# Group normalisation, four-head self-attention, output projection and residual add per image

A Trainium2 kernel in raw Bass, and a series of changes to it. Each change is traced through the code, then its result is given.

The kernel is raw per-engine code: SP issues most DMAs, PE does every matmul and transpose, ACT evacuates PSUM and takes exponentials, and DVE and the pool engine form low fp16 parts, maxima, statistics and residuals. Each image has 32 slots (four heads, two query halves, four key steps), and every engine walks the same slot loop after its own prologue. In a slot PE computes scores into one of two `st` tiles, row maxima for a later unit into `mx0` or `mx1`, at most one side job from `JOBS` in the bank `gen`, and the weighted values of four slots earlier into `pv`. Counting semaphores order the engines: `s_gen_full` tells ACT that a job is written, `bank_empty` makes PE wait until the previous job has left `gen`, and `s_mx_full` and `s_mx_free` pass the maxima banks between PE and DVE. A prologue computes image 0's normalisation, its first projections and its first maxima before the slots begin.

## The kernel

This version passes the check below.

~~~python
from contextlib import ExitStack
import concourse.bass as bass
from concourse import mybir
F32 = mybir.dt.float32
F16 = mybir.dt.float16
ALU = mybir.AluOpType
ACT = mybir.ActivationFunctionType
AX = mybir.AxisListType
def attention_block(nc, x, gn_w, gn_b, wq, bq, wk, bk, wv, bv, wp, bp, out):
    B, C, IH, IW = x.shape
    HW = IH * IW
    P = 128
    HEADS = 4
    D = C // HEADS
    GROUP = C // 32
    CT = C // P
    NK = HW // P
    HALF = HW // 2
    QT = HALF // P
    UNITS = HEADS * 2
    SPU = 4
    CPS = NK // SPU
    SLOTS = UNITS * SPU
    TOTAL = B * SLOTS
    LAG = 4
    TAIL = LAG + 9
    MX_AHEAD = 6
    MXJ = 2 * QT + 1
    PR = 8
    PB = 3
    PV = D + 1
    EPS = 1e-5
    Z_SCALE = 512.0
    W_SCALE = 1024.0
    QKV_SCALE = 32.0
    M_SCALE = QKV_SCALE * QKV_SCALE
    O_SCALE = 128.0
    P_LOG = 8.317766166719343
    SM_SCALE = D ** -0.5
    x_v = x.rearrange("b (t p) h w -> b p t (h w)", p=P)
    out_v = out.rearrange("b (t p) h w -> b p t (h w)", p=P)
    JOBS = {0: ("k", 1, 1, 0), 1: ("y", 0, 0, -1), 2: ("q", 1, 1, 0), 3: ("y", 1, 0, -1), 4: ("mean", 0, 0, 1),
            5: ("o", 1, 1, -1), 7: ("y", 0, 1, -1), 8: ("var", 0, 0, 1), 9: ("y", 1, 1, -1), 10: ("v", 1, 0, 0),
            12: ("v", 1, 1, 0), 14: ("o", 0, 0, 0), 17: ("k", 0, 0, 1), 18: ("k", 0, 1, 1), 19: ("q", 0, 0, 1),
            20: ("q", 0, 1, 1), 21: ("o", 0, 1, 0), 23: ("v", 0, 0, 1), 25: ("v", 0, 1, 1), 27: ("k", 1, 0, 1),
            28: ("q", 1, 0, 1), 29: ("o", 1, 0, 0)}
    TAIL_JOBS = {0: ("y", 0, 0, -1), 2: ("y", 1, 0, -1), 4: ("o", 1, 1, -1), 5: ("y", 0, 1, -1), 6: ("y", 1, 1, -1)}
    FIRST_JOBS = [("q", 0, 0), ("k", 0, 0), ("k", 0, 1), ("q", 0, 1), ("k", 1, 0), ("q", 1, 0)]
    FIRST_IMAGE = {4: ("v", 0, 1, 0), 6: ("mean", 0, 0, 1)}
    MAX_AFTER = ((), (), ((0, 0), (0, 1)), ((0, 2), (0, 3)), ((0, 4), (0, 5)), ((0, 6), (0, 7)))
    WARM = 6
    LONG = ("k", "q", "v", "y")
    ctx = ExitStack()
    with ctx:
        def sb(name, shape, dt=F32):
            return ctx.enter_context(nc.sbuf_tensor(name, shape, dt))
        def sem(name):
            return ctx.enter_context(nc.semaphore(name))
        ident = sb("ident", [P, P])
        group_avg = sb("group_avg", [P, P])
        w_in = {n: sb(f"w_in_{n}", [P, CT, C]) for n in "kqvp"}
        w_hi = {n: sb(f"w_hi_{n}", [P, CT, C], F16) for n in "kqvp"}
        w_lo = {n: sb(f"w_lo_{n}", [P, CT, C], F16) for n in "kqvp"}
        vec_rows = sb("vec_rows", [6 * CT, P])
        vec_cols = sb("vec_cols", [P, 6 * CT])
        vec = {n: vec_cols[:, CT * m:CT * (m + 1)] for m, n in enumerate(("gn_w", "gn_b", "k", "q", "v", "p"))}
        bias_s = {n: sb(f"bias_s_{n}", [P, CT]) for n in "kq"}
        beta_z = sb("beta_z", [P, CT])
        bv_o = sb("bv_o", [P, CT])
        xin = sb("xin", [P, CT, HW])
        bn = sb("bn", [P, CT, 2, 6])
        mv = sb("mv", [P, CT, 2])
        gmean = sb("gmean", [P, CT])
        dev = sb("dev", [P, CT])
        dev2 = sb("dev2", [P, CT])
        gvar = sb("gvar", [P, CT])
        veps = sb("veps", [P, CT])
        expo = sb("expo", [P, CT])
        eps = sb("eps", [P, CT])
        first_use = sb("first_use", [P, CT])
        rstd = sb("rstd", [P, CT])
        rstd_g = sb("rstd_g", [P, CT])
        z_a = sb("z_a", [P, CT])
        z_m = sb("z_m", [P, CT])
        z_b = sb("z_b", [P, CT])
        z_hi = sb("z_hi", [P, CT, HW], F16)
        z_lo = sb("z_lo", [P, CT, HW], F16)
        e32 = {n: sb(f"e32_{n}", [P, 2, HALF]) for n in "kq"}
        kq_hi = {n: sb(f"st_hi_{n}", [P, HW], F16) for n in "kq"}
        kq_lo = {n: sb(f"st_lo_{n}", [P, HW], F16) for n in "kq"}
        k_both = sb("k_both", [P, HEADS, HW], F16)
        q_twice = sb("q_twice", [P, HEADS, HW], F16)
        k_one = sb("k_one", [D + 1, HEADS, HW], F16)
        q_max = sb("q_max", [D + 1, HEADS, HW], F16)
        v_hi = sb("v_hi", [P, CT, NK, 2, PV], F16)
        v_lo = sb("v_lo", [P, CT, NK, 2, D], F16)
        mx8 = sb("mx8", [P, 2, QT, 2])
        mx4 = sb("mx4", [P, 2, QT])
        shift_row = sb("shift_row", [QT, 2, P], F16)
        p32 = sb("p32", [P, PB, CPS * HALF])
        p_hi = sb("p_hi", [P, PR, CPS, HALF], F16)
        p_lo = sb("p_lo", [P, PR, CPS, HALF], F16)
        rden = sb("rden", [P, 2, QT])
        o32 = sb("o32", [P, 2, QT, P])
        oT_hi = sb("oT_hi", [P, CT, HW], F16)
        oT_lo = sb("oT_lo", [P, CT, HW], F16)
        y32 = sb("y32", [P, CT, HW])
        xres = sb("xres", [P, CT, HW])
        def pb(name, n=1):
            return ctx.enter_context(nc.psum_tensor(name, [P, 512 * n], F32))
        st = [pb("st0", 2), pb("st1", 2)]
        mxb = [pb("mx0"), pb("mx1")]
        pv = pb("pv")
        gen = pb("gen")
        weight_banks = [st[1][:, 0:512], st[1][:, 512:1024], mxb[0], mxb[1]]
        first_banks = [st[0][:, 0:512], st[0][:, 512:1024], st[1][:, 0:512], st[1][:, 512:1024],
                       st[0][:, 0:512], st[0][:, 512:1024]]
        pv_v = pv[:, 0:QT * PV].rearrange("p (t n) -> p t n", n=PV)
        s_w = {n: sem(f"s_w_{n}") for n in "kqvp"}
        s_vec = sem("s_vec")
        s_xin = [sem(f"s_xin{t}") for t in range(CT)]
        s_x0 = [[sem(f"s_x0_{t}{j}") for j in range(2)] for t in range(CT)]
        s_xres = sem("s_xres")
        s_const = sem("s_const")
        s_cfill = sem("s_cfill")
        s_vecT = sem("s_vecT")
        s_cols = sem("s_cols")
        s_col_sc = sem("s_col_sc")
        s_wT = sem("s_wT")
        s_whi = sem("s_whi")
        s_wlo = sem("s_wlo")
        s_mv = sem("s_mv")
        s_gmean = sem("s_gmean")
        s_dev = sem("s_dev")
        s_gvar = sem("s_gvar")
        s_za = sem("s_za")
        s_zhi = sem("s_zhi")
        s_zlo = [sem(f"s_zlo{t}") for t in range(CT)]
        s_rstd = sem("s_rstd")
        s_z0_32 = sem("s_z0_32")
        s_z0_hi = sem("s_z0_hi")
        s_z0_lo = sem("s_z0_lo")
        s_gen_full = sem("s_gen_full")
        s_e32 = {n: sem(f"s_e32_{n}") for n in "kq"}
        s_hi = {n: sem(f"s_hi_{n}") for n in "kqvo"}
        s_lo = {n: sem(f"s_lo_{n}") for n in "kqvo"}
        s_dup = {n: sem(f"s_dup_{n}") for n in "kq"}
        s_first = [sem(f"s_first{h}") for h in range(2)]
        s_first_q1 = sem("s_first_q1")
        s_mx_full = sem("s_mx_full")
        s_mx_free = sem("s_mx_free")
        s_shift = sem("s_shift")
        s_shift_dma = sem("s_shift_dma")
        s_st = sem("s_st")
        s_exp = sem("s_exp")
        s_plo_dve = sem("s_plo_dve")
        s_plo_pool = sem("s_plo_pool")
        s_pv = sem("s_pv")
        s_o32 = sem("s_o32")
        s_y = sem("s_y")
        s_yx = sem("s_yx")
        s_out = sem("s_out")
        s_ones = sem("s_ones")
        block = ctx.enter_context(nc.Block())
        def wait(eng, s, v):
            if v > 0:
                eng.wait_ge(s, v)
        def place(G):
            return divmod(G, SLOTS)
        def job_at(G):
            b, g = place(G)
            table = TAIL_JOBS if b == B else {**JOBS, **FIRST_IMAGE} if b == 0 else JOBS
            if G < 0 or g not in table:
                return None
            kind, i, j, rel = table[g]
            return (kind, i, j, b + rel) if 0 <= b + rel < B else None
        def tail_bank(G):
            return st[0][:, 0:512] if G == TOTAL + max(TAIL_JOBS) else gen
        def nth(i, j, b):
            return 4 * b + 2 * i + j
        def slot_of(G):
            return G if 0 <= G < TOTAL else None
        def maxima_at(G):
            U, n = divmod(G + MX_AHEAD, SPU)
            return (U, 2 * n) if U < B * UNITS else None
        def mx_part(U, j):
            return (j % QT, j // QT) if U < 2 else (j // 2, j % 2)
        def shift_at(G):
            return (G + 2) // SPU if G % SPU == 2 and (G + 2) // SPU < B * UNITS else None
        def long_at(G):
            todo = job_at(G)
            return todo is not None and todo[0] in LONG
        def unit(U):
            b, u = divmod(U, UNITS)
            return b, 2 * (u // 4) + u % 2, (u // 2) % 2
        def lo_on_dve(G):
            return G % 2 == 0
        def wait_p_lo(eng, G):
            wait(eng, s_plo_dve if lo_on_dve(G) else s_plo_pool, G // 2 + 1)
        def halves(j):
            return slice(j * HALF, (j + 1) * HALF)
        def v_rows(tile, i, j):
            return tile[:, i, 4 * j:4 * j + 4, :, 0:D].rearrange("p c h d -> p (c h) d")
        def p_full(G):
            tile = st[G % 2][:, :] if lo_on_dve(G) else p32[:, G // 2 % PB, :]
            return tile.rearrange("p (c n) -> p c n", n=HALF)
        def then_drain(eng, ins):
            eng.drain()
        def about_group_mean(eng, b):
            wait(eng, s_gmean, b + 1)
            wait(eng, s_mv, b + 1)
            then_drain(eng, eng.tensor_tensor(dev[:, :], mv[:, :, 0], gmean[:, :], ALU.subtract))
            then_drain(eng, eng.tensor_tensor(dev[:, :], dev[:, :], dev[:, :], ALU.mult))
            eng.tensor_tensor(dev2[:, :], dev[:, :], mv[:, :, 1], ALU.add).then_inc(s_dev, 1)
        def z_low(eng, b, t):
            wait(eng, s_zhi, CT * (b - 1) + t + 1)
            eng.tensor_tensor(z_lo[:, t, :], xin[:, t, :], z_hi[:, t, :], ALU.subtract).then_inc(s_zlo[t], 1)
        def wait_z(eng, b, j=1):
            if b == 0:
                wait(eng, s_z0_lo, CT * (j + 1))
            else:
                for t in range(CT):
                    wait(eng, s_zlo[t], b)
        def low_kq(eng, kind, i, j, b):
            wait(eng, s_hi[kind], nth(i, j, b) + 1)
            eng.tensor_tensor(kq_lo[kind][:, halves(j)], e32[kind][:, j, :], kq_hi[kind][:, halves(j)],
                              ALU.subtract).then_inc(s_lo[kind], 1)
        @block.sync
        def _(sp):
            for t in range(CT):
                for j in range(2):
                    sp.dma_start(xin[:, t, halves(j)], x_v[0, :, t, halves(j)]).then_inc(s_x0[t][j], 16)
            for n, w in (("q", wq), ("k", wk), ("v", wv), ("p", wp)):
                sp.dma_start(w_in[n][:, :, :], w.rearrange("(t p) c -> p t c", p=P)).then_inc(s_w[n], 16)
            def load_next(b, t):
                wait_z(sp, b - 1)
                sp.dma_start(xin[:, t, :], x_v[b, :, t, :]).then_inc(s_xin[t], 16)
            def dup(n, p, b, h, signal):
                wait(sp, (s_lo if n == "k" else s_hi)[n], nth(p, 1, b) + 1)
                top, second = (k_both, kq_lo[n]) if n == "k" else (q_twice, kq_hi[n])
                rows = slice(h * D, (h + 1) * D)
                sp.dma_start(top[0:D, 2 * p + h, :], kq_hi[n][rows, :]).then_inc(signal, 16)
                sp.dma_start(top[D:P, 2 * p + h, :], second[rows, :]).then_inc(signal, 16)
            def dup_low(n, p, b, signal):
                wait(sp, s_lo[n], nth(p, 1, b) + 1)
                dst, src = (k_one, kq_hi[n]) if n == "k" else (q_max, kq_lo[n])
                for h in range(2):
                    sp.dma_start(dst[0:D, 2 * p + h, :], src[h * D:(h + 1) * D, :]).then_inc(signal, 16)
            def dup_all(n, p, b):
                for h in range(2):
                    dup(n, p, b, h, s_dup[n])
                dup_low(n, p, b, s_dup[n])
            def shift_to_row(U):
                _, head, half = unit(U)
                wait(sp, s_mx_free, MXJ * (U + 1))
                sp.dma_start(q_max[D:D + 1, head, halves(half)], shift_row[:, U % 2, :]).then_inc(s_shift_dma, 16)
            def store(b, j):
                for i in range(CT):
                    wait(sp, s_yx, 4 * b + 2 * j + i + 1)
                    sp.dma_start(out_v[b, :, i, halves(j)], y32[:, i, halves(j)]).then_inc(s_out, 16)
            def slot(G):
                b, g = place(G)
                U = shift_at(G)
                if U is not None:
                    shift_to_row(U)
                if g == 2 and b < B:
                    dup_all("k", 1, b)
                if g == 4 and b < B:
                    dup_all("q", 1, b)
                if b > 0 and g == (5 if b < B else 3):
                    store(b - 1, 0)
                if b > 0 and g == (11 if b < B else 7):
                    store(b - 1, 1)
                if g in (17, 18) and b + 2 < B:
                    load_next(b + 2, g - 17)
                if g == 27 and b < B:
                    wait(sp, s_yx, 4 * b)
                    sp.dma_start(xres[:, :, :], x_v[b]).then_inc(s_xres, 16)
                if g == 21 and b + 1 < B:
                    dup_all("k", 0, b + 1)
                if g == 22 and b + 1 < B:
                    dup_all("q", 0, b + 1)
            def first_twice(h, j):
                wait(sp, s_hi["q"], j + 1)
                for rows in (slice(0, D), slice(D, P)):
                    sp.dma_start(q_twice[rows, h, halves(j)], kq_hi["q"][h * D:(h + 1) * D, halves(j)])\
                      .then_inc(s_first_q1 if j else s_first[h], 16)
            def first_low(h, j):
                wait(sp, s_lo["q"], j + 1)
                sp.dma_start(q_max[0:D, h, halves(j)], kq_lo["q"][h * D:(h + 1) * D, halves(j)])\
                  .then_inc(s_first_q1 if j else s_first[h], 16)
            def first_keys(h):
                rows = slice(h * D, (h + 1) * D)
                wait(sp, s_hi["k"], 2)
                sp.dma_start(k_both[0:D, h, :], kq_hi["k"][rows, :]).then_inc(s_first[h], 16)
                sp.dma_start(k_one[0:D, h, :], kq_hi["k"][rows, :]).then_inc(s_first[h], 16)
                wait(sp, s_lo["k"], 2)
                sp.dma_start(k_both[D:P, h, :], kq_lo["k"][rows, :]).then_inc(s_first[h], 16)
            for h in range(2):
                first_twice(h, 0)
            for h in range(2):
                first_keys(h)
                first_low(h, 0)
            shift_to_row(0)
            for t in range(CT):
                load_next(1, t)
            for h in range(2):
                first_twice(h, 1)
                first_low(h, 1)
            for signal in s_first:
                sp.wait_ge(signal, 16 * 6)
            sp.sem_inc(s_dup["k"], 16 * 6)
            sp.wait_ge(s_first_q1, 16 * 6)
            sp.sem_inc(s_dup["q"], 16 * 6)
            for G in range(TOTAL + TAIL):
                slot(G)
            sp.wait_ge(s_out, 16 * 4 * B)
        @block.tensor
        def _(pe):
            held = []
            def bank_empty():
                if not held:
                    return
                kind, i, j, b = held.pop()
                if kind in "kq":
                    wait(pe, s_e32[kind], nth(i, j, b) + 1)
                elif kind in "vo":
                    wait(pe, s_lo[kind], nth(i, j, b) + 1)
                elif kind == "y":
                    wait(pe, s_y, 4 * b + i + 2 * j + 1)
                else:
                    wait(pe, {"mean": s_gmean, "var": s_gvar}[kind], b + 1)
            def parts(dst, lhs, rhs, first=True):
                for t in range(CT):
                    (lh, ll), (rh, rl) = lhs(t), rhs(t)
                    for n, (a, c) in enumerate(((lh, rh), (lh, rl), (ll, rh))):
                        yield nc.tensor.matmul(dst, a, c, start=first and t == 0 and n == 0,
                                               stop=t == CT - 1 and n == 2, skip_group_check=True)
            def job(kind, i, j, b, bank=gen):
                if kind in "kqv":
                    wait_z(pe, b, j)
                if kind == "mean":
                    wait(pe, s_mv, b + 1)
                if kind == "var":
                    wait(pe, s_dev, b + 1)
                if kind == "o":
                    wait(pe, s_o32, UNITS * b + 4 * i + 2 * j + 2)
                if kind == "y":
                    wait(pe, s_lo["o"], nth(1, j, b) + 1)
                if bank is gen:
                    bank_empty()
                half = halves(j)
                o = slice(i * P, (i + 1) * P)
                if kind in "kq":
                    for mm in parts(bank[:, :], lambda t: (w_hi[kind][:, t, o], w_lo[kind][:, t, o]),
                                    lambda t: (z_hi[:, t, half], z_lo[:, t, half])):
                        last = mm
                if kind == "v":
                    for c in range(4):
                        k = slice((4 * j + c) * P, (4 * j + c + 1) * P)
                        for mm in parts(bank[:, c * P:(c + 1) * P], lambda t: (z_hi[:, t, k], z_lo[:, t, k]),
                                        lambda t: (w_hi["v"][:, t, o], w_lo["v"][:, t, o]), first=c == 0):
                            last = mm
                if kind == "y":
                    for mm in parts(bank[:, :], lambda t: (w_hi["p"][:, t, o], w_lo["p"][:, t, o]),
                                    lambda t: (oT_hi[:, t, half], oT_lo[:, t, half])):
                        last = mm
                if kind == "o":
                    for q in range(QT):
                        last = nc.tensor.transpose(bank[:, q * P:(q + 1) * P], o32[:, j, q, :], ident[:, :])
                if kind == "mean":
                    last = nc.tensor.matmul(bank[:, 0:CT], group_avg[:, :], mv[:, :, 0], start=True, stop=True)
                if kind == "var":
                    last = nc.tensor.matmul(bank[:, 0:CT], group_avg[:, :], dev2[:, :], start=True, stop=True)
                last.then_inc(s_gen_full, 1)
                if bank is gen:
                    held.append((kind, i, j, b))
            def maximum(U, j):
                _, head, half = unit(U)
                wait(pe, s_mx_free, MXJ * U + j - 1)
                tile, part = mx_part(U, j)
                q = half * HALF + tile * P
                nc.tensor.matmul(mxb[(MXJ * U + j) % 2][:, :], q_twice[:, head, q:q + P], k_both[:, head, halves(part)],
                                 start=True, stop=True).then_inc(s_mx_full, 1)
            def shift_transpose(U):
                n = MXJ * U + MXJ - 1
                wait(pe, s_mx_free, n - 1)
                wait(pe, s_shift, U + 1)
                nc.tensor.transpose(mxb[n % 2][0:QT, 0:P], mx4[:, U % 2, :], ident[:, :]).then_inc(s_mx_full, 1)
            def scores(G):
                U, s = divmod(G, SPU)
                _, head, half = unit(U)
                q = halves(half)
                if s == 0:
                    wait(pe, s_shift_dma, 16 * (U + 1))
                if lo_on_dve(G) and G > 1:
                    wait_p_lo(pe, G - 2)
                else:
                    wait(pe, s_exp, G - 1)
                for c in range(CPS):
                    k = slice((CPS * s + c) * P, (CPS * s + c + 1) * P)
                    dst = st[G % 2][:, c * HALF:(c + 1) * HALF]
                    nc.tensor.matmul(dst, k_both[:, head, k], q_twice[:, head, q], start=True, stop=False)
                    last = nc.tensor.matmul(dst, k_one[:, head, k], q_max[:, head, q], start=False, stop=True)
                last.then_inc(s_st, 1)
            def weigh(G):
                U, s = divmod(G, SPU)
                b, head, _ = unit(U)
                wait_p_lo(pe, G)
                if s == 0:
                    wait(pe, s_o32, U)
                if U % 4 == 0 and s % 2 == 0:
                    wait(pe, s_lo["v"], U // 2 + 1 + s // 2)
                for c in range(CPS):
                    k = CPS * s + c
                    vh, vl = v_hi[:, head // 2, k, head % 2, :], v_lo[:, head // 2, k, head % 2, :]
                    for q in range(QT):
                        qs = slice(q * P, (q + 1) * P)
                        hi, lo = p_hi[:, G % PR, c, qs], p_lo[:, G % PR, c, qs]
                        nc.tensor.matmul(pv_v[:, q, :], hi, vh, start=k == 0 and q == 0,
                                         stop=False, skip_group_check=True)
                        nc.tensor.matmul(pv_v[:, q, 0:D], hi, vl, start=False, stop=False, skip_group_check=True)
                        last = nc.tensor.matmul(pv_v[:, q, :], lo, vh, start=False,
                                                stop=k == NK - 1, skip_group_check=True)
                last.then_inc(s_pv, 1)
            def slot(G):
                if G < TOTAL:
                    scores(G)
                done, top, todo, old = shift_at(G), maxima_at(G), job_at(G), slot_of(G - LAG)
                early = done is not None and long_at(G)
                if early:
                    job(*todo)
                if done is not None:
                    shift_transpose(done)
                if top:
                    U, n = top
                    if n == 0 and (U % 4 == 0 or U == 2):
                        for kind in "kq":
                            wait(pe, s_dup[kind], 16 * 6 * (U // 4 + 1))
                    if (U, n) == (1, 4):
                        pe.wait_ge(s_first[1], 16 * 6)
                    maximum(U, n)
                if todo and not early:
                    job(*todo, tail_bank(G))
                if early and old is not None:
                    weigh(old)
                if top:
                    maximum(U, n + 1)
                if old is not None and not early:
                    weigh(old)
            def transpose_weights(m, n):
                pe.wait_ge(s_w[n], 16)
                for t in range(CT):
                    for o in range(CT):
                        last = nc.tensor.transpose(weight_banks[m][:, t * C + o * P:t * C + (o + 1) * P],
                                                   w_in[n][:, o, t * P:(t + 1) * P], ident[:, :])
                last.then_inc(s_wT, 1)
            def first_maximum(U, j):
                half, rows = halves(j // QT), slice(U * D, (U + 1) * D)
                wait(pe, s_hi["q"], 1)
                wait(pe, s_hi["k"], j // QT + 1)
                wait(pe, s_mx_free, MXJ * U + j - 1)
                q = j % QT * P
                nc.tensor.matmul(mxb[(MXJ * U + j) % 2][:, :], kq_hi["q"][rows, q:q + P], kq_hi["k"][rows, half],
                                 start=True, stop=True).then_inc(s_mx_full, 1)
            pe.wait_ge(s_const, 2)
            pe.wait_ge(s_vec, 16 * 6)
            nc.tensor.transpose(pv[:, 0:6 * CT], vec_rows[:, :], ident[0:6 * CT, 0:6 * CT]).then_inc(s_vecT, 1)
            job("mean", 0, 0, 0)
            transpose_weights(0, "q")
            job("var", 0, 0, 0)
            for m, n in ((1, "k"), (2, "v"), (3, "p")):
                transpose_weights(m, n)
            pe.wait_ge(s_cols, 1)
            for n in range(WARM):
                nc.tensor.matmul(pv[:, 0:P], ident[:, :], group_avg[:, :], start=True, stop=True)
            for n, ((kind, i, j), bank) in enumerate(zip(FIRST_JOBS, first_banks)):
                pe.wait_ge(s_wlo, {"q": 1, "k": 2, "v": 3}[kind])
                if n >= 4:
                    pe.wait_ge(*((s_e32["q"], 1), (s_e32["k"], 1))[n - 4])
                job(kind, i, j, 0, bank)
                if n == 2:
                    pe.wait_ge(s_wlo, 4)
                for U, j in MAX_AFTER[n]:
                    first_maximum(U, j)
                if n == 5:
                    shift_transpose(0)
            for j in range(2):
                first_maximum(1, j)
            job("v", 0, 0, 0)
            for j in range(2, 4):
                first_maximum(1, j)
            pe.wait_ge(s_e32["k"], 3)
            pe.wait_ge(s_e32["q"], 3)
            pe.wait_ge(s_first[0], 16 * 6)
            pe.wait_ge(s_ones, 2)
            for G in range(TOTAL + TAIL):
                slot(G)
        @block.scalar
        def _(act):
            filled = [0]
            for m, a in enumerate((gn_w, gn_b, bk, bq, bv, bp)):
                act.dma_start(vec_rows[CT * m:CT * (m + 1), :], a.rearrange("(t p) -> t p", p=P)).then_inc(s_vec, 16)
            act.wait_ge(s_const, 2)
            nc.scalar.activation(first_use[:, :], eps[:, :], ACT.Exp)
            def bank_full():
                filled[0] += 1
                act.wait_ge(s_gen_full, filled[0])
            def job(kind, i, j, b, bank=gen):
                bank_full()
                if kind in "kq":
                    wait(act, s_lo[kind], nth(i, j, b) - 1)
                    nc.scalar.activation(e32[kind][:, j, :], bank[:, :], ACT.Identity, bias=bias_s[kind][:, i:i + 1],
                                         scale=QKV_SCALE / (Z_SCALE * W_SCALE)).then_inc(s_e32[kind], 1)
                if kind == "v":
                    nc.scalar.activation(v_rows(v_hi, i, j), bank[:, :].rearrange("p (n d) -> p n d", d=D), ACT.Copy,
                                         scale=QKV_SCALE / (Z_SCALE * W_SCALE)).then_inc(s_hi["v"], 1)
                if kind == "o":
                    nc.scalar.activation(oT_hi[:, i, halves(j)], bank[:, :], ACT.Identity, bias=bv_o[:, i:i + 1])\
                      .then_inc(s_hi["o"], 1)
                if kind == "y":
                    wait(act, s_out, 64 * b)
                    nc.scalar.activation(y32[:, i, halves(j)], bank[:, :], ACT.Identity,
                                         bias=vec["p"][:, i:i + 1], scale=1.0 / (O_SCALE * W_SCALE)).then_inc(s_y, 1)
                if kind == "mean":
                    nc.scalar.activation(gmean[:, :], bank[:, 0:CT], ACT.Copy).then_inc(s_gmean, 1)
                if kind == "var":
                    nc.scalar.activation(gvar[:, :], bank[:, 0:CT], ACT.Copy).then_inc(s_gvar, 1)
            def exponent(G):
                scores = st[G % 2][:, :].rearrange("p (c n) -> p c n", n=HALF)
                wait(act, s_st, G + 1)
                wait(act, s_pv, G + 1 - PR)
                nc.scalar.activation(p_hi[:, G % PR, :, :], scores, ACT.Exp, scale=SM_SCALE / M_SCALE)
                if not lo_on_dve(G) and G >= 2 * PB:
                    wait_p_lo(act, G - 2 * PB)
                nc.scalar.activation(p_full(G), scores, ACT.Exp, scale=SM_SCALE / M_SCALE).then_inc(s_exp, 1)
            def slot(G):
                b, g = place(G)
                if G < TOTAL:
                    exponent(G)
                todo = job_at(G)
                if todo:
                    job(*todo, tail_bank(G))
                if g in (13, 14) and b + 1 < B:
                    z_high(b + 1, g - 13)
            def z_high(b, t):
                wait(act, s_za, b + 1)
                for dst in (z_hi, xin):
                    last = nc.scalar.activation(dst[:, t, :], xin[:, t, :], ACT.Identity, bias=z_b[:, t:t + 1],
                                                scale=z_a[:, t:t + 1])
                last.then_inc(s_zhi, 1)
            def split_weights(m):
                act.wait_ge(s_wT, m + 1)
                nc.scalar.activation(w_hi["qkvp"[m]][:, :, :], weight_banks[m].rearrange("p (t o) -> p t o", t=CT),
                                     ACT.Copy, scale=W_SCALE).then_inc(s_whi, 1)
            job("mean", 0, 0, 0)
            split_weights(0)
            job("var", 0, 0, 0)
            split_weights(1)
            split_weights(2)
            for j in range(2):
                for t in range(CT):
                    act.wait_ge(s_z0_32, CT * j + t + 1)
                    nc.scalar.activation(z_hi[:, t, halves(j)], xin[:, t, halves(j)], ACT.Copy).then_inc(s_z0_hi, 1)
            split_weights(3)
            act.wait_ge(s_col_sc, 4)
            for (kind, i, j), bank in zip(FIRST_JOBS, first_banks):
                job(kind, i, j, 0, bank)
            job("v", 0, 0, 0)
            for G in range(TOTAL + TAIL):
                slot(G)
        @block.vector
        def _(dve):
            def then(ins):
                dve.drain()
            def row_max(U, j):
                wait(dve, s_mx_full, MXJ * U + j + 1)
                tile, part = mx_part(U, j)
                nc.vector.reduce_max(mx8[:, U % 2, tile, part:part + 1], mxb[(MXJ * U + j) % 2][:, :], AX.X)\
                  .then_inc(s_mx_free, 1)
            def join_max(U):
                wait(dve, s_mx_free, MXJ * U + 2 * QT)
                nc.vector.reduce_max(mx4[:, U % 2, :], mx8[:, U % 2, :, :], AX.X)\
                  .then_inc(s_shift, 1)
            def row_out(U):
                n = MXJ * U + MXJ - 1
                wait(dve, s_mx_full, n + 1)
                wait(dve, s_shift_dma, 16 * (U - 1))
                nc.vector.tensor_scalar(shift_row[:, U % 2, :], mxb[n % 2][0:QT, 0:P], -1.0 / M_SCALE,
                                        P_LOG / SM_SCALE, ALU.mult, ALU.add).then_inc(s_mx_free, 1)
            def low(kind, i, j, b):
                wait(dve, s_hi[kind], nth(i, j, b) + 1)
                if kind == "v":
                    hi, lo, scale = v_rows(v_hi, i, j), v_rows(v_lo, i, j), QKV_SCALE / (Z_SCALE * W_SCALE)
                    full = gen[:, :].rearrange("p (n d) -> p n d", d=D)
                else:
                    hi, lo, scale = oT_hi[:, i, halves(j)], oT_lo[:, i, halves(j)], bv_o[:, i:i + 1]
                    full = gen[:, :]
                nc.vector.scalar_tensor_tensor(out=lo, in0=full, scalar=scale, in1=hi,
                                               op0=ALU.mult if kind == "v" else ALU.add, op1=ALU.subtract)\
                  .then_inc(s_lo[kind], 1)
            def p_low(G):
                wait(dve, s_exp, G + 1)
                nc.vector.tensor_tensor(p_lo[:, G % PR, :, :], p_full(G), p_hi[:, G % PR, :, :], ALU.subtract)\
                  .then_inc(s_plo_dve, 1)
            def normalise(U):
                _, head, half = unit(U)
                wait(dve, s_pv, SPU * (U + 1))
                then(nc.vector.reciprocal(rden[:, U % 2, :], pv_v[:, :, D]))
                nc.vector.tensor_tensor(o32[:, half, :, (U % 2) * D:(U % 2 + 1) * D], pv_v[:, :, 0:D],
                                        rden[:, U % 2, :].unsqueeze(2).to_broadcast([P, QT, D]), ALU.mult)\
                  .then_inc(s_o32, 1)
            def channel_stats(b, t):
                wait(dve, s_xin[t], 16 * b)
                for n in range(2):
                    if b == 0:
                        wait(dve, s_x0[t][n], 16)
                    then(nc.vector.bn_stats(bn[:, t, n, :], xin[:, t, n * 512:(n + 1) * 512]))
                ins = nc.vector.bn_aggr(mv[:, t, :], bn[:, t, :, :].rearrange("p n s -> p (n s)"))
                if t == CT - 1:
                    ins.then_inc(s_mv, 1)
            def residual(i, j, b):
                wait(dve, s_y, 4 * b + i + 2 * j + 1)
                wait(dve, s_xres, 16 * (b + 1))
                nc.vector.tensor_tensor(y32[:, i, halves(j)], y32[:, i, halves(j)], xres[:, i, halves(j)], ALU.add)\
                  .then_inc(s_yx, 1)
            def slot(G):
                b, g = place(G)
                s = G % SPU
                old = slot_of(G - LAG - 1)
                if old is not None and old % SPU == SPU - 1:
                    normalise(old // SPU)
                done, top = shift_at(G), maxima_at(G)
                early = done is not None and long_at(G)
                if slot_of(G - 1) is not None and lo_on_dve(G - 1):
                    p_low(G - 1)
                U, n = top or (None, None)
                todo = job_at(G - 1)
                if early and todo and todo[0] in "vo":
                    low(*todo)
                if done is not None:
                    row_out(done)
                if top:
                    row_max(U, n)
                if not early and todo and todo[0] in "vo":
                    low(*todo)
                if todo and todo[0] == "y" and G > TOTAL:
                    residual(*todo[1:])
                if top:
                    row_max(U, n + 1)
                if top and n == 2 * QT - 2:
                    join_max(U)
                if b + 1 < B and g in ((1, 3) if b == 0 else (0, 2)):
                    channel_stats(b + 1, g // 2)
            def split_weights(m):
                wait(dve, s_whi, m + 1)
                nc.vector.scalar_tensor_tensor(out=w_lo["qkvp"[m]][:, :, :],
                                               in0=weight_banks[m].rearrange("p (t o) -> p t o", t=CT), scalar=W_SCALE,
                                               in1=w_hi["qkvp"[m]][:, :, :], op0=ALU.mult, op1=ALU.subtract)\
                  .then_inc(s_wlo, 1)
            def first_z(j):
                for t in range(CT):
                    nc.vector.tensor_scalar(xin[:, t, halves(j)], xin[:, t, halves(j)], z_a[:, t:t + 1],
                                            z_b[:, t:t + 1], ALU.mult, ALU.add).then_inc(s_z0_32, 1)
            def first_z_low(j):
                for t in range(CT):
                    wait(dve, s_z0_hi, CT * j + t + 1)
                    nc.vector.tensor_tensor(z_lo[:, t, halves(j)], xin[:, t, halves(j)], z_hi[:, t, halves(j)],
                                            ALU.subtract).then_inc(s_z0_lo, 1)
            nc.vector.memset(v_hi[:, :, :, :, D], QKV_SCALE / O_SCALE).then_inc(s_ones, 1)
            for t in range(CT):
                channel_stats(0, t)
            dve.wait_ge(s_vecT, 1)
            nc.vector.tensor_copy(vec_cols[:, :], pv[:, 0:6 * CT]).then_inc(s_cols, 1)
            dve.wait_ge(s_cols, 1)
            for dst, n, scale in ((beta_z, "gn_b", Z_SCALE), (bias_s["q"], "q", QKV_SCALE),
                                  (bias_s["k"], "k", QKV_SCALE), (bv_o, "v", O_SCALE)):
                nc.vector.tensor_scalar(dst[:, :], vec[n], scale, None, ALU.mult).then_inc(s_col_sc, 1)
            about_group_mean(dve, 0)
            split_weights(0)
            dve.wait_ge(s_rstd, 1)
            nc.vector.tensor_tensor(rstd_g[:, :], rstd[:, :], vec["gn_w"], ALU.mult)
            then(nc.vector.tensor_tensor(z_a[:, :], rstd[:, :], rstd[:, :], ALU.mult))
            then(nc.vector.scalar_tensor_tensor(out=z_a[:, :], in0=z_a[:, :], scalar=-0.5 * Z_SCALE, in1=veps[:, :],
                                                op0=ALU.mult, op1=ALU.mult))
            then(nc.vector.scalar_tensor_tensor(out=z_a[:, :], in0=z_a[:, :], scalar=1.5 * Z_SCALE, in1=rstd_g[:, :],
                                                op0=ALU.add, op1=ALU.mult))
            then(nc.vector.tensor_tensor(z_m[:, :], gmean[:, :], z_a[:, :], ALU.mult))
            nc.vector.tensor_tensor(z_b[:, :], beta_z[:, :], z_m[:, :], ALU.subtract).then_inc(s_za, 1)
            wait(dve, s_za, 1)
            first_z(0)
            split_weights(1)
            first_z(1)
            first_z_low(0)
            first_z_low(1)
            split_weights(2)
            split_weights(3)
            low_kq(dve, "k", 0, 0, 0)
            row_max(0, 0)
            for j in range(1, MXJ - 1):
                row_max(0, j)
            join_max(0)
            row_out(0)
            for j in range(2):
                row_max(1, j)
            low("v", 0, 0, 0)
            for j in range(2, 4):
                row_max(1, j)
            for G in range(TOTAL + TAIL):
                slot(G)
        @block.gpsimd
        def _(pool):
            def then(ins):
                pool.drain()
            def first_rstd(b):
                wait(pool, s_gvar, b + 1)
                then(nc.gpsimd.tensor_tensor(veps[:, :], gvar[:, :], eps[:, :], ALU.add))
                nc.gpsimd.tensor_tensor(rstd[:, :], veps[:, :], expo[:, :], ALU.pow).then_inc(s_rstd, 1)
            def norm_factors(b):
                first_rstd(b)
                pool.drain()
                then(nc.gpsimd.tensor_tensor(z_a[:, :], rstd[:, :], rstd[:, :], ALU.mult))
                then(nc.gpsimd.tensor_tensor(z_a[:, :], z_a[:, :], veps[:, :], ALU.mult))
                then(nc.gpsimd.tensor_scalar(z_a[:, :], z_a[:, :], -0.5 * Z_SCALE, 1.5 * Z_SCALE, ALU.mult, ALU.add))
                then(nc.gpsimd.tensor_tensor(z_a[:, :], z_a[:, :], rstd[:, :], ALU.mult))
                then(nc.gpsimd.tensor_tensor(z_a[:, :], z_a[:, :], vec["gn_w"], ALU.mult))
                then(nc.gpsimd.tensor_tensor(z_m[:, :], gmean[:, :], z_a[:, :], ALU.mult))
                nc.gpsimd.tensor_tensor(z_b[:, :], beta_z[:, :], z_m[:, :], ALU.subtract).then_inc(s_za, 1)
            def high(kind, i, j, b):
                wait(pool, s_e32[kind], nth(i, j, b) + 1)
                wait(pool, s_dup[kind], 16 * 6 * (2 * b + i))
                if (i, b) == (1, 0):
                    wait(pool, s_mx_full, MXJ + 4)
                nc.gpsimd.tensor_copy(kq_hi[kind][:, halves(j)], e32[kind][:, j, :]).then_inc(s_hi[kind], 1)
            def residual(i, j, b):
                wait(pool, s_y, 4 * b + i + 2 * j + 1)
                wait(pool, s_xres, 16 * (b + 1))
                nc.gpsimd.tensor_tensor(y32[:, i, halves(j)], y32[:, i, halves(j)], xres[:, i, halves(j)], ALU.add)\
                  .then_inc(s_yx, 1)
            def p_low(G):
                wait(pool, s_exp, G + 1)
                nc.gpsimd.tensor_tensor(p_lo[:, G % PR, :, :], p_full(G), p_hi[:, G % PR, :, :], ALU.subtract)\
                  .then_inc(s_plo_pool, 1)
            def slot(G):
                b, g = place(G)
                todo = job_at(G - 1)
                if todo and todo[0] in "kq":
                    high(*todo)
                    low_kq(pool, *todo)
                if slot_of(G - 1) is not None and not lo_on_dve(G - 1):
                    p_low(G - 1)
                if todo and todo[0] == "y" and G <= TOTAL:
                    residual(*todo[1:])
                if todo and todo[0] == "mean":
                    about_group_mean(pool, b + 1)
                if todo and todo[0] == "var":
                    norm_factors(b + 1)
                if b + 1 < B and g in (14, 15):
                    z_low(pool, b + 1, g - 14)
            nc.gpsimd.memset(ident[:, :], 0.0).then_inc(s_cfill, 1)
            nc.gpsimd.memset(group_avg[:, :], 1.0 / GROUP).then_inc(s_cfill, 1)
            nc.gpsimd.memset(expo[:, :], -0.5).then_inc(s_cfill, 1)
            nc.gpsimd.memset(eps[:, :], EPS).then_inc(s_cfill, 1)
            pool.wait_ge(s_cfill, 4)
            nc.gpsimd.affine_select(out=ident[:, :], in_=ident[:, :], compare_op=ALU.not_equal, fill=1.0, base=0,
                                    pattern=[[-1, P]], channel_multiplier=1).then_inc(s_const, 1)
            blocks = group_avg[:, :].rearrange("p (g n) -> p g n", n=GROUP)
            then(nc.gpsimd.affine_select(out=blocks, in_=blocks, compare_op=ALU.is_ge, fill=0.0, base=0,
                                         pattern=[[-GROUP, P // GROUP], [0, GROUP]], channel_multiplier=1))
            nc.gpsimd.affine_select(out=blocks, in_=blocks, compare_op=ALU.is_ge, fill=0.0, base=GROUP - 1,
                                    pattern=[[GROUP, P // GROUP], [0, GROUP]], channel_multiplier=-1)\
              .then_inc(s_const, 1)
            pool.drain()
            nc.gpsimd.memset(k_one[D:D + 1, :, :], M_SCALE).then_inc(s_ones, 1)
            pool.drain()
            first_rstd(0)
            high("q", 0, 0, 0)
            high("k", 0, 0, 0)
            high("k", 0, 1, 0)
            wait(pool, s_lo["k"], 1)
            low_kq(pool, "k", 0, 1, 0)
            low_kq(pool, "q", 0, 0, 0)
            high("q", 0, 1, 0)
            low_kq(pool, "q", 0, 1, 0)
            for kind in "kq":
                high(kind, 1, 0, 0)
                low_kq(pool, kind, 1, 0, 0)
            for G in range(TOTAL + TAIL):
                slot(G)
_INS = ["x", "L0_conv_gn_w", "L0_conv_gn_b", "L0_conv_wq", "L0_conv_bq", "L0_conv_wk", "L0_conv_bk",
        "L0_conv_wv", "L0_conv_bv", "L0_conv_wp", "L0_conv_bp"]
def kernel(**inputs):
    import numpy as _np
    import concourse.bacc as _bacc
    from concourse import mybir as _mybir
    from concourse.bass_utils import run_bass_kernel_spmd as _run
    nc = _bacc.Bacc("TRN2", target_bir_lowering=False, num_devices=1)
    arrays, args = {}, []
    for name in _INS:
        a = _np.ascontiguousarray(inputs[name])
        arrays[f"in_{name}_dram"] = a
        args.append(nc.dram_tensor(f"in_{name}_dram", a.shape, _mybir.dt.from_np(a.dtype), kind="ExternalInput").ap())
    shape = inputs["x"].shape
    args.append(nc.dram_tensor("out_0_dram", shape, _mybir.dt.float32, kind="ExternalOutput").ap())
    attention_block(nc, *args)
    r = _run(nc, [arrays], core_ids=[0])
    return r.results[0]["out_0_dram"]
~~~

## The check

Each version is built for the chip and then run in the instruction-level simulator with its race detector on. The run must end, and the outputs must be finite and agree with the reference within bounds. A version can fail by a data race (a PSUM bank conflict among them), a semaphore race, a deadlock, NaN or inf, wrong values, a read of memory that it has not written, or a refusal by the build. The simulator fills memory that was never written with NaN and refuses most reads of bytes that still belong to an earlier tile.

## Change 1, to the kernel above

~~~diff
--- before.py
+++ after.py
@@ -327,7 +327,7 @@
                 elif kind in "vo":
                     wait(pe, s_lo[kind], nth(i, j, b) + 1)
                 elif kind == "y":
-                    wait(pe, s_y, 4 * b + i + 2 * j + 1)
+                    wait(pe, s_yx, 4 * b + i + 2 * j + 1)
                 else:
                     wait(pe, {"mean": s_gmean, "var": s_gvar}[kind], b + 1)
             def parts(dst, lhs, rhs, first=True):
~~~

When PE's `bank_empty` frees `gen` after a `y` job, it now waits on `s_yx`, raised by the residual add, instead of `s_y`, raised by ACT's evacuation. Two things are to be checked: whether `s_yx` reaching the awaited count implies that ACT has finished reading that job from `gen`, and whether every `residual` can raise `s_yx` without needing work that PE issues after `bank_empty`.

`residual(i, j, b)` starts by waiting for `s_y` at `4 * b + i + 2 * j + 1`, and its add then raises `s_yx`. Let n be 4b + i + 2j. Only n residuals have smaller numbers, so n + 1 increments include one that waited for `s_y` at n + 1 or more. PE issues job n + 1 only after this wait, so those n + 1 `s_y` increments include ACT's read of job n. `gen` is free when PE passes.

The `y` jobs sit in slots 1, 3, 7 and 9, and each residual comes one pool slot later, behind `p_low` of the `y` slot. PE issued those scores ahead of the `y` job. `xres` is loaded at `g == 27`, ahead of the `shift_to_row` at `g == 30` that the next image's `scores` await. In the tail the adds that PE awaits are DVE's in slots TOTAL + 1 and TOTAL + 3; DVE's preceding `normalise` needs `weigh(TOTAL - 5)`, issued in slot TOTAL - 1. Image B - 1's `xres` load waits only for residuals of earlier images. Each residual completes without later PE work.

Verdict: it passes the check.

Result: the version passed the check.

## Change 2, to the kernel above

~~~diff
--- before.py
+++ after.py
@@ -46,7 +46,7 @@
             28: ("q", 1, 0, 1), 29: ("o", 1, 0, 0)}
     TAIL_JOBS = {0: ("y", 0, 0, -1), 2: ("y", 1, 0, -1), 4: ("o", 1, 1, -1), 5: ("y", 0, 1, -1), 6: ("y", 1, 1, -1)}
     FIRST_JOBS = [("q", 0, 0), ("k", 0, 0), ("k", 0, 1), ("q", 0, 1), ("k", 1, 0), ("q", 1, 0)]
-    FIRST_IMAGE = {4: ("v", 0, 1, 0), 6: ("mean", 0, 0, 1)}
+    FIRST_IMAGE = {1: ("v", 0, 0, 0), 3: ("v", 0, 1, 0)}
     MAX_AFTER = ((), (), ((0, 0), (0, 1)), ((0, 2), (0, 3)), ((0, 4), (0, 5)), ((0, 6), (0, 7)))
     WARM = 6
     LONG = ("k", "q", "v", "y")
@@ -409,8 +409,8 @@
                 wait_p_lo(pe, G)
                 if s == 0:
                     wait(pe, s_o32, U)
-                if U % 4 == 0 and s % 2 == 0:
-                    wait(pe, s_lo["v"], U // 2 + 1 + s // 2)
+                    if U % 4 == 0:
+                        wait(pe, s_lo["v"], U // 2 + 2)
                 for c in range(CPS):
                     k = CPS * s + c
                     vh, vl = v_hi[:, head // 2, k, head % 2, :], v_lo[:, head // 2, k, head % 2, :]
@@ -485,10 +485,7 @@
                     first_maximum(U, j)
                 if n == 5:
                     shift_transpose(0)
-            for j in range(2):
-                first_maximum(1, j)
-            job("v", 0, 0, 0)
-            for j in range(2, 4):
+            for j in range(4):
                 first_maximum(1, j)
             pe.wait_ge(s_e32["k"], 3)
             pe.wait_ge(s_e32["q"], 3)
@@ -566,7 +563,6 @@
             act.wait_ge(s_col_sc, 4)
             for (kind, i, j), bank in zip(FIRST_JOBS, first_banks):
                 job(kind, i, j, 0, bank)
-            job("v", 0, 0, 0)
             for G in range(TOTAL + TAIL):
                 slot(G)
         @block.vector
@@ -650,8 +646,9 @@
                     row_max(U, n + 1)
                 if top and n == 2 * QT - 2:
                     join_max(U)
-                if b + 1 < B and g in ((1, 3) if b == 0 else (0, 2)):
-                    channel_stats(b + 1, g // 2)
+                if b + 1 < B:
+                    if g in (0, 2):
+                        channel_stats(b + 1, g // 2)
             def split_weights(m):
                 wait(dve, s_whi, m + 1)
                 nc.vector.scalar_tensor_tensor(out=w_lo["qkvp"[m]][:, :, :],
@@ -701,10 +698,7 @@
                 row_max(0, j)
             join_max(0)
             row_out(0)
-            for j in range(2):
-                row_max(1, j)
-            low("v", 0, 0, 0)
-            for j in range(2, 4):
+            for j in range(4):
                 row_max(1, j)
             for G in range(TOTAL + TAIL):
                 slot(G)
@@ -751,12 +745,13 @@
                     p_low(G - 1)
                 if todo and todo[0] == "y" and G <= TOTAL:
                     residual(*todo[1:])
-                if todo and todo[0] == "mean":
-                    about_group_mean(pool, b + 1)
-                if todo and todo[0] == "var":
-                    norm_factors(b + 1)
-                if b + 1 < B and g in (14, 15):
-                    z_low(pool, b + 1, g - 14)
+                if b + 1 < B:
+                    if g == 5:
+                        about_group_mean(pool, b + 1)
+                    if g == 9:
+                        norm_factors(b + 1)
+                    if g in (14, 15):
+                        z_low(pool, b + 1, g - 14)
             nc.gpsimd.memset(ident[:, :], 0.0).then_inc(s_cfill, 1)
             nc.gpsimd.memset(group_avg[:, :], 1.0 / GROUP).then_inc(s_cfill, 1)
             nc.gpsimd.memset(expo[:, :], -0.5).then_inc(s_cfill, 1)
~~~

Image 0's first `v` job moves from the prologue into the slots, `FIRST_IMAGE` now places the first two `v` jobs at slots 1 and 3, and the `s_lo["v"]` wait and statistics steps are rescheduled. Two things are to be checked: whether the `low` calls of these two jobs can finish without needing anything behind `weigh(0)`, and whether `mean` and `var` precede the pool steps at `g == 5` and `g == 9`.

PE issues the two `v` jobs in slots 1 and 3 and `weigh(0)` in slot 4, since `LAG` is 4. PE and ACT both count 8 on `s_gen_full` before the slots. ACT evacuates behind `exponent(1)` and `exponent(3)`, whose `s_pv` values 2 - 8 and 4 - 8 are skipped. DVE runs the first `low` in slot 2 ahead of `row_out(1)`, because the `q` job there makes `early` true; PE's `bank_empty` awaits that `low` before `shift_transpose(1)`. The second `low` runs in DVE slot 4 behind `row_max(2, 4)`, whose maximum PE issues before its slot-4 job and `weigh(0)`. `s_lo["v"]` reaches 2, which is `U // 2 + 2` for U = 0.

`JOBS` supplies `mean` at slot 4 and `var` at slot 8. `channel_stats(1, 1)` in DVE slot 2 raises `s_mv` to 2 for `mean`. The pool step at `g == 5` awaits `s_gmean` from slot 4 and raises `s_dev`, which `var` awaits; `g == 9` awaits `s_gvar` from slot 8. Every producer precedes its consumer.

Verdict: it passes the check.

Result: the version passed the check.

## Change 3, on top of change 2

~~~diff
--- before.py
+++ after.py
@@ -46,7 +46,7 @@
             28: ("q", 1, 0, 1), 29: ("o", 1, 0, 0)}
     TAIL_JOBS = {0: ("y", 0, 0, -1), 2: ("y", 1, 0, -1), 4: ("o", 1, 1, -1), 5: ("y", 0, 1, -1), 6: ("y", 1, 1, -1)}
     FIRST_JOBS = [("q", 0, 0), ("k", 0, 0), ("k", 0, 1), ("q", 0, 1), ("k", 1, 0), ("q", 1, 0)]
-    FIRST_IMAGE = {1: ("v", 0, 0, 0), 3: ("v", 0, 1, 0)}
+    FIRST_IMAGE = {4: ("v", 0, 1, 0), 6: ("mean", 0, 0, 1)}
     MAX_AFTER = ((), (), ((0, 0), (0, 1)), ((0, 2), (0, 3)), ((0, 4), (0, 5)), ((0, 6), (0, 7)))
     WARM = 6
     LONG = ("k", "q", "v", "y")
@@ -409,8 +409,8 @@
                 wait_p_lo(pe, G)
                 if s == 0:
                     wait(pe, s_o32, U)
-                    if U % 4 == 0:
-                        wait(pe, s_lo["v"], U // 2 + 2)
+                if U % 4 == 0 and s % 2 == 0:
+                    wait(pe, s_lo["v"], U // 2 + 1 + s // 2)
                 for c in range(CPS):
                     k = CPS * s + c
                     vh, vl = v_hi[:, head // 2, k, head % 2, :], v_lo[:, head // 2, k, head % 2, :]
@@ -698,7 +698,10 @@
                 row_max(0, j)
             join_max(0)
             row_out(0)
-            for j in range(4):
+            for j in range(2):
+                row_max(1, j)
+            low("v", 0, 0, 0)
+            for j in range(2, 4):
                 row_max(1, j)
             for G in range(TOTAL + TAIL):
                 slot(G)
~~~

`FIRST_IMAGE` again puts `v` at slot 4 and `mean` at slot 6, `weigh` splits its `s_lo["v"]` wait, and DVE's prologue calls `low("v", 0, 0, 0)`. Two things are to be checked: whether PE and ACT run the job whose `s_hi["v"]` that `low` awaits, and whether the pool's `about_group_mean` at `g == 5` can wait for a `mean` at slot 6.

DVE's prologue runs `row_max(1, 0)` and `row_max(1, 1)`, then `low("v", 0, 0, 0)`, which waits for `s_hi["v"]` at 1. The prologue jobs of PE and ACT are `mean`, `var` and the six `q` and `k` entries of `FIRST_JOBS`. The first `v` that ACT evacuates is `("v", 0, 1, 0)` in slot 4.

ACT finishes `exponent(0)` in slot 0 and then awaits `s_gen_full` at 9, the `k` job that PE issues in slot 0. Ahead of that job PE issues `maximum(1, 4)`, which needs `s_mx_free` at 9 + 4 - 1 = 12. DVE has given eight row maxima, one `row_out` and two more: 11. The twelfth is `row_max(1, 2)`, behind `low`. So DVE waits for ACT's slot 4, ACT for PE's slot-0 job, and PE for DVE.

The pool's wait at `g == 5` is harmless in itself: to issue `mean` in slot 6 PE needs only `p_low(1)` from the pool's slots, done in pool slot 2. The circle closes before any of this starts.

Verdict: it deadlocks.

Result: the version deadlocked.

~~~text
DeadlockException: Deadlock detected!
simulate(): machine quiescent with 13 timeline(s) still parked — deadlock:
  Core 0: DVE waits for ACT, ACT waits for PE, PE waits for DVE.
  Core 0: DVE is stuck at I-6786 (TensorScalarPtr, kernel.py:595): s_hi_v (Sem137) is 0 and must be >= 1. ACT I-5939 (Activation, kernel.py:513) would add 1, but comes 12 instructions after I-5921, where ACT is stuck; 14 more instructions would add to it.
  Core 0: ACT is stuck at I-5921 (EventSemaphore, just before kernel.py:510): s_gen_full (Sem132) is 8 and must be >= 9. PE I-497 (Matmult, kernel.py:337) would add 1, but comes 7 instructions after I-489, where PE is stuck; 78 more instructions would add to it.
  Core 0: PE is stuck at I-489 (Matmult, kernel.p
~~~

## Change 4, on top of change 2

~~~diff
--- before.py
+++ after.py
@@ -46,7 +46,7 @@
             28: ("q", 1, 0, 1), 29: ("o", 1, 0, 0)}
     TAIL_JOBS = {0: ("y", 0, 0, -1), 2: ("y", 1, 0, -1), 4: ("o", 1, 1, -1), 5: ("y", 0, 1, -1), 6: ("y", 1, 1, -1)}
     FIRST_JOBS = [("q", 0, 0), ("k", 0, 0), ("k", 0, 1), ("q", 0, 1), ("k", 1, 0), ("q", 1, 0)]
-    FIRST_IMAGE = {1: ("v", 0, 0, 0), 3: ("v", 0, 1, 0)}
+    FIRST_IMAGE = {4: ("v", 0, 1, 0), 6: ("mean", 0, 0, 1)}
     MAX_AFTER = ((), (), ((0, 0), (0, 1)), ((0, 2), (0, 3)), ((0, 4), (0, 5)), ((0, 6), (0, 7)))
     WARM = 6
     LONG = ("k", "q", "v", "y")
@@ -114,7 +114,7 @@
         gen = pb("gen")
         weight_banks = [st[1][:, 0:512], st[1][:, 512:1024], mxb[0], mxb[1]]
         first_banks = [st[0][:, 0:512], st[0][:, 512:1024], st[1][:, 0:512], st[1][:, 512:1024],
-                       st[0][:, 0:512], st[0][:, 512:1024]]
+                       st[0][:, 0:512], st[0][:, 512:1024], st[1][:, 0:512], st[1][:, 512:1024]]
         pv_v = pv[:, 0:QT * PV].rearrange("p (t n) -> p t n", n=PV)
         s_w = {n: sem(f"s_w_{n}") for n in "kqvp"}
         s_vec = sem("s_vec")
@@ -169,7 +169,7 @@
             return divmod(G, SLOTS)
         def job_at(G):
             b, g = place(G)
-            table = TAIL_JOBS if b == B else {**JOBS, **FIRST_IMAGE} if b == 0 else JOBS
+            table = JOBS if b < B else TAIL_JOBS
             if G < 0 or g not in table:
                 return None
             kind, i, j, rel = table[g]
@@ -302,8 +302,6 @@
                 first_keys(h)
                 first_low(h, 0)
             shift_to_row(0)
-            for t in range(CT):
-                load_next(1, t)
             for h in range(2):
                 first_twice(h, 1)
                 first_low(h, 1)
@@ -312,6 +310,8 @@
             sp.sem_inc(s_dup["k"], 16 * 6)
             sp.wait_ge(s_first_q1, 16 * 6)
             sp.sem_inc(s_dup["q"], 16 * 6)
+            for t in range(CT):
+                load_next(1, t)
             for G in range(TOTAL + TAIL):
                 slot(G)
             sp.wait_ge(s_out, 16 * 4 * B)
@@ -477,18 +477,17 @@
             for n, ((kind, i, j), bank) in enumerate(zip(FIRST_JOBS, first_banks)):
                 pe.wait_ge(s_wlo, {"q": 1, "k": 2, "v": 3}[kind])
                 if n >= 4:
-                    pe.wait_ge(*((s_e32["q"], 1), (s_e32["k"], 1))[n - 4])
+                    pe.wait_ge(*((s_e32["q"], 1), (s_e32["k"], 1), (s_e32["k"], 2), (s_e32["q"], 2))[n - 4])
                 job(kind, i, j, 0, bank)
                 if n == 2:
                     pe.wait_ge(s_wlo, 4)
+                if n == 5:
+                    shift_transpose(0)
                 for U, j in MAX_AFTER[n]:
                     first_maximum(U, j)
-                if n == 5:
-                    shift_transpose(0)
-            for j in range(4):
-                first_maximum(1, j)
             pe.wait_ge(s_e32["k"], 3)
             pe.wait_ge(s_e32["q"], 3)
+            pe.wait_ge(s_lo["v"], 2)
             pe.wait_ge(s_first[0], 16 * 6)
             pe.wait_ge(s_ones, 2)
             for G in range(TOTAL + TAIL):
@@ -588,13 +587,14 @@
                 wait(dve, s_hi[kind], nth(i, j, b) + 1)
                 if kind == "v":
                     hi, lo, scale = v_rows(v_hi, i, j), v_rows(v_lo, i, j), QKV_SCALE / (Z_SCALE * W_SCALE)
-                    full = gen[:, :].rearrange("p (n d) -> p n d", d=D)
+                    full = low_bank[0][:, :].rearrange("p (n d) -> p n d", d=D)
                 else:
                     hi, lo, scale = oT_hi[:, i, halves(j)], oT_lo[:, i, halves(j)], bv_o[:, i:i + 1]
-                    full = gen[:, :]
+                    full = low_bank[0][:, :]
                 nc.vector.scalar_tensor_tensor(out=lo, in0=full, scalar=scale, in1=hi,
                                                op0=ALU.mult if kind == "v" else ALU.add, op1=ALU.subtract)\
                   .then_inc(s_lo[kind], 1)
+            low_bank = [gen]
             def p_low(G):
                 wait(dve, s_exp, G + 1)
                 nc.vector.tensor_tensor(p_lo[:, G % PR, :, :], p_full(G), p_hi[:, G % PR, :, :], ALU.subtract)\
@@ -694,12 +694,18 @@
             split_weights(3)
             low_kq(dve, "k", 0, 0, 0)
             row_max(0, 0)
-            for j in range(1, MXJ - 1):
+            row_max(0, 1)
+            low_kq(dve, "k", 0, 1, 0)
+            for j in range(2, MXJ - 1):
                 row_max(0, j)
             join_max(0)
             row_out(0)
             for j in range(4):
                 row_max(1, j)
+            for (kind, i, j), bank in zip(FIRST_JOBS[6:], first_banks[6:]):
+                low_bank[0] = bank
+                low(kind, i, j, 0)
+            low_bank[0] = gen
             for G in range(TOTAL + TAIL):
                 slot(G)
         @block.gpsimd
@@ -772,8 +778,6 @@
             high("q", 0, 0, 0)
             high("k", 0, 0, 0)
             high("k", 0, 1, 0)
-            wait(pool, s_lo["k"], 1)
-            low_kq(pool, "k", 0, 1, 0)
             low_kq(pool, "q", 0, 0, 0)
             high("q", 0, 1, 0)
             low_kq(pool, "q", 0, 1, 0)
~~~

`first_banks` grows to eight, `job_at` drops `FIRST_IMAGE`, `low` reads through `low_bank`, and the prologue's maxima, `load_next` and `low_kq` calls are rearranged. Two things are to be checked: whether `shift_transpose(0)` gets its `s_shift` from maxima issued before it, and whether the jobs listed in `FIRST_JOBS` bring `s_lo["v"]` to the 2 that PE awaits before the slots.

`MAX_AFTER[2]` to `MAX_AFTER[4]` list (0, 0) to (0, 5), and `MAX_AFTER[5]` lists (0, 6) and (0, 7). For n == 5 PE now issues `shift_transpose(0)` ahead of that loop. Inside, its count is MXJ - 1 = 8, and it waits for `s_mx_free` at 7, then for `s_shift` at 1. DVE raises `s_mx_free` once per `row_max`, so the six maxima issued give 6. `row_max(0, 6)` waits for `s_mx_full` at 7, which `first_maximum(0, 6)` raises, and that matmul stands behind the transpose on PE. PE waits for DVE and DVE for PE. `join_max(0)`, the source of `s_shift`, needs `s_mx_free` at 8. SP's `shift_to_row(0)`, which needs 9, and ACT's `exponent(0)`, which needs `s_st` at 1, stay behind them.

`FIRST_JOBS` has six entries, all `q` or `k`, so `FIRST_JOBS[6:]` is empty and the new DVE loop calls `low` zero times. `pe.wait_ge(s_lo["v"], 2)` faces a count of 0, a second endless wait. PE meets the transpose first, since it lies inside the job loop ahead of that line.

Verdict: it deadlocks.

Result: the version deadlocked.

~~~text
DeadlockException: Deadlock detected!
simulate(): machine quiescent with 18 timeline(s) still parked — deadlock:
  core 0 I-452: parked on SemWait { wait: SyncWait { sync_type: semaphore, id: 149, ant_name: Some("s_mx_free"), wait_mode: sem_ge_imm, wait_value: Some(7), wait_reg: None }, receive_overhead_ns: 12 }
  core 0 I-5869: parked on SemWait { wait: SyncWait { sync_type: semaphore, id: 152, ant_name: Some("s_st"), wait_mode: sem_ge_imm, wait_value: Some(1), wait_reg: None }, receive_overhead_ns: 8 }
  core 0 I-5870: parked on DeviceAcquire { device: Engine { engine: Activation, component: WAIT_STAGE }, role: OTHER, parts: DeviceParts { mask: 65535, mode: 0 } }
  core 0 I-5872: parked on DeviceAcquire { device: Engine { engine: Activation, component: WAIT_STAGE }, role: OTHER, parts: DeviceParts { mask: 65535, mode: 0 } }
[cut]
~~~

## Change 5, on top of change 2

~~~diff
--- before.py
+++ after.py
@@ -563,6 +563,7 @@
             act.wait_ge(s_col_sc, 4)
             for (kind, i, j), bank in zip(FIRST_JOBS, first_banks):
                 job(kind, i, j, 0, bank)
+            job("v", 0, 0, 0)
             for G in range(TOTAL + TAIL):
                 slot(G)
         @block.vector
~~~

ACT's prologue gains a `job("v", 0, 0, 0)` call after the `FIRST_JOBS` loop, ahead of its first slot. Two things are to be checked: whether each `s_gen_full` count that ACT awaits belongs to the same job that PE wrote into the bank, and whether the `v_hi` rows for each image-0 `v` job are filled from that job's result before `low` reads them.

PE raises `s_gen_full` for `mean`, `var` and six `FIRST_JOBS`, which makes 8; its ninth is `k` (1, 1) in slot 0 and its tenth `v` (0, 0) in slot 1. ACT's added call awaits count 9, so it handles `k` (1, 1) as a `v`. ACT then runs `exponent(0)`, and its slot-0 `k` job awaits count 10.

In slot 1 PE issues `scores(1)` and `maximum(1, 6)`, then enters the `v` job. `bank_empty` pops `("k", 1, 1, 0)` and waits for `s_e32["k"]` at 4. The three prologue `k` evacuations have made 3, and the fourth is ACT's slot-0 job. That job needs the tenth `s_gen_full`, raised by the matmuls behind PE's wait. PE waits for ACT and ACT for PE.

The `v_hi` rows of (0, 0) have already received projected keys from `gen`, and `s_hi["v"]` stands at 1, so `low` would accept them: a second fault. It stays unread, because DVE's slot-2 `low` lies behind `row_max(1, 7)`, whose maximum follows PE's blocked job.

Verdict: it deadlocks.

Result: the version deadlocked.

~~~text
DeadlockException: Deadlock detected!
simulate(): machine quiescent with 47 timeline(s) still parked — deadlock:
  core 0 I-102: parked on SemWait { wait: SyncWait { sync_type: semaphore, id: 149, ant_name: Some("s_mx_free"), wait_mode: sem_ge_imm, wait_value: Some(18), wait_reg: None }, receive_overhead_ns: 0 }
  core 0 I-508: parked on DeviceAcquire { device: Engine { engine: PE, component: WAIT_STAGE }, role: OTHER, parts: DeviceParts { mask: 65535, mode: 0 } }
  core 0 I-508: parked on SemWait { wait: SyncWait { sync_type: semaphore, id: 133, ant_name: Some("s_e32_k"), wait_mode: sem_ge_imm, wait_value: Some(4), wait_reg: None }, receive_overhead_ns: 29 }
  core 0 I-509: parked on DeviceAcquire { device: Engine { engine: PE, component: WAIT_STAGE }, role: OTHER, parts: DeviceParts { mask: 65535, mode: 0 } }
[cut]
~~~

## Change 6, on top of change 2

~~~diff
--- before.py
+++ after.py
@@ -45,9 +45,9 @@
             20: ("q", 0, 1, 1), 21: ("o", 0, 1, 0), 23: ("v", 0, 0, 1), 25: ("v", 0, 1, 1), 27: ("k", 1, 0, 1),
             28: ("q", 1, 0, 1), 29: ("o", 1, 0, 0)}
     TAIL_JOBS = {0: ("y", 0, 0, -1), 2: ("y", 1, 0, -1), 4: ("o", 1, 1, -1), 5: ("y", 0, 1, -1), 6: ("y", 1, 1, -1)}
-    FIRST_JOBS = [("q", 0, 0), ("k", 0, 0), ("k", 0, 1), ("q", 0, 1), ("k", 1, 0), ("q", 1, 0)]
-    FIRST_IMAGE = {1: ("v", 0, 0, 0), 3: ("v", 0, 1, 0)}
-    MAX_AFTER = ((), (), ((0, 0), (0, 1)), ((0, 2), (0, 3)), ((0, 4), (0, 5)), ((0, 6), (0, 7)))
+    FIRST_JOBS = [("q", 0, 0), ("k", 0, 0), ("k", 0, 1), ("q", 0, 1), ("k", 1, 0), ("q", 1, 0),
+                  ("v", 0, 0), ("v", 0, 1)]
+    MAX_AFTER = ((), (), ((0, 0), (0, 1)), ((0, 2), (0, 3), (0, 4), (0, 5)), ((0, 6), (0, 7)), ((1, 0), (1, 1)), ((1, 2), (1, 3)), ())
     WARM = 6
     LONG = ("k", "q", "v", "y")
     ctx = ExitStack()
@@ -114,7 +114,7 @@
         gen = pb("gen")
         weight_banks = [st[1][:, 0:512], st[1][:, 512:1024], mxb[0], mxb[1]]
         first_banks = [st[0][:, 0:512], st[0][:, 512:1024], st[1][:, 0:512], st[1][:, 512:1024],
-                       st[0][:, 0:512], st[0][:, 512:1024]]
+                       st[0][:, 0:512], st[0][:, 512:1024], st[1][:, 0:512], st[1][:, 512:1024]]
         pv_v = pv[:, 0:QT * PV].rearrange("p (t n) -> p t n", n=PV)
         s_w = {n: sem(f"s_w_{n}") for n in "kqvp"}
         s_vec = sem("s_vec")
@@ -169,7 +169,7 @@
             return divmod(G, SLOTS)
         def job_at(G):
             b, g = place(G)
-            table = TAIL_JOBS if b == B else {**JOBS, **FIRST_IMAGE} if b == 0 else JOBS
+            table = JOBS if b < B else TAIL_JOBS
             if G < 0 or g not in table:
                 return None
             kind, i, j, rel = table[g]
@@ -302,8 +302,6 @@
                 first_keys(h)
                 first_low(h, 0)
             shift_to_row(0)
-            for t in range(CT):
-                load_next(1, t)
             for h in range(2):
                 first_twice(h, 1)
                 first_low(h, 1)
@@ -312,6 +310,8 @@
             sp.sem_inc(s_dup["k"], 16 * 6)
             sp.wait_ge(s_first_q1, 16 * 6)
             sp.sem_inc(s_dup["q"], 16 * 6)
+            for t in range(CT):
+                load_next(1, t)
             for G in range(TOTAL + TAIL):
                 slot(G)
             sp.wait_ge(s_out, 16 * 4 * B)
@@ -477,18 +477,17 @@
             for n, ((kind, i, j), bank) in enumerate(zip(FIRST_JOBS, first_banks)):
                 pe.wait_ge(s_wlo, {"q": 1, "k": 2, "v": 3}[kind])
                 if n >= 4:
-                    pe.wait_ge(*((s_e32["q"], 1), (s_e32["k"], 1))[n - 4])
+                    pe.wait_ge(*((s_e32["q"], 1), (s_e32["k"], 1), (s_e32["k"], 2), (s_e32["q"], 2))[n - 4])
                 job(kind, i, j, 0, bank)
                 if n == 2:
                     pe.wait_ge(s_wlo, 4)
+                if n == 5:
+                    shift_transpose(0)
                 for U, j in MAX_AFTER[n]:
                     first_maximum(U, j)
-                if n == 5:
-                    shift_transpose(0)
-            for j in range(4):
-                first_maximum(1, j)
             pe.wait_ge(s_e32["k"], 3)
             pe.wait_ge(s_e32["q"], 3)
+            pe.wait_ge(s_lo["v"], 2)
             pe.wait_ge(s_first[0], 16 * 6)
             pe.wait_ge(s_ones, 2)
             for G in range(TOTAL + TAIL):
@@ -563,6 +562,7 @@
             act.wait_ge(s_col_sc, 4)
             for (kind, i, j), bank in zip(FIRST_JOBS, first_banks):
                 job(kind, i, j, 0, bank)
+            job("v", 0, 0, 0)
             for G in range(TOTAL + TAIL):
                 slot(G)
         @block.vector
@@ -595,6 +595,7 @@
                 nc.vector.scalar_tensor_tensor(out=lo, in0=full, scalar=scale, in1=hi,
                                                op0=ALU.mult if kind == "v" else ALU.add, op1=ALU.subtract)\
                   .then_inc(s_lo[kind], 1)
+            low_bank = [gen]
             def p_low(G):
                 wait(dve, s_exp, G + 1)
                 nc.vector.tensor_tensor(p_lo[:, G % PR, :, :], p_full(G), p_hi[:, G % PR, :, :], ALU.subtract)\
@@ -694,12 +695,18 @@
             split_weights(3)
             low_kq(dve, "k", 0, 0, 0)
             row_max(0, 0)
-            for j in range(1, MXJ - 1):
+            row_max(0, 1)
+            low_kq(dve, "k", 0, 1, 0)
+            for j in range(2, MXJ - 1):
                 row_max(0, j)
             join_max(0)
             row_out(0)
             for j in range(4):
                 row_max(1, j)
+            for (kind, i, j), bank in zip(FIRST_JOBS[6:], first_banks[6:]):
+                low_bank[0] = bank
+                low(kind, i, j, 0)
+            low_bank[0] = gen
             for G in range(TOTAL + TAIL):
                 slot(G)
         @block.gpsimd
@@ -772,8 +779,6 @@
             high("q", 0, 0, 0)
             high("k", 0, 0, 0)
             high("k", 0, 1, 0)
-            wait(pool, s_lo["k"], 1)
-            low_kq(pool, "k", 0, 1, 0)
             low_kq(pool, "q", 0, 0, 0)
             high("q", 0, 1, 0)
             low_kq(pool, "q", 0, 1, 0)
~~~

Image 0's first two `v` jobs join `FIRST_JOBS` with banks in `st[1]`, `FIRST_IMAGE` goes, maxima are redistributed, `load_next` and `low_kq` move, and ACT's prologue gains a `job("v", 0, 0, 0)`. Two things are to be checked: whether `low` reads each prologue `v` result from the bank PE wrote, and whether ACT's `bank_full` counts match PE's `s_gen_full` increments job for job.

PE writes the prologue `v` (0, 0) into `st[1][:, 0:512]`, and ACT evacuates that bank and raises `s_hi["v"]` to 1. DVE's loop sets `low_bank[0] = bank` and calls `low`, whose operand is `full = gen[:, :].rearrange("p (n d) -> p n d", d=D)`, whatever `low_bank` holds. In `gen` PE has by then written `mean` and `var` at `bank[:, 0:CT]`, 2 columns of 512. The next `gen` job is `k` (1, 1) in slot 0, behind `pe.wait_ge(s_lo["v"], 2)`, so it follows both calls of `low`. The first call reads 510 columns that were never written. On a chip, `v_lo` would be formed from unrelated bytes.

ACT's counts are 2 + 8 = 10 for the matched prologue jobs, and its added `job("v", 0, 0, 0)` awaits 11, which is `k` (1, 1). The slot-0 `k` evacuation would then await 12, the slot-2 `q`, whose `bank_empty` needs that same evacuation: a second fault, a deadlock. It is met later, since count 11 needs PE's slot 0, behind both `low` calls.

Verdict: it reads memory that it has not written, or goes out of bounds.

Result: the version read memory that it had not written, or went out of bounds.

~~~text
RuntimeError: Attempt to read data for psum tensor gen (id: 6) accessed memory that's partially uninitialized
~~~
